# Finer-grained load waits at kernel start and before the feed-forward phase, with PE and vector work reordered at the phase boundary

A Trainium2 kernel in raw Bass, reviewed for correctness before it was run.

## The reference

~~~python
import numpy as np
import jax
import jax.numpy as jnp
def _softmax(x, axis=-1):
    return jax.nn.softmax(x, axis=axis)
def _gelu(x):
    return jax.nn.gelu(x, approximate=True)
def _silu(x):
    return jax.nn.silu(x)
def _sigmoid(x):
    return jax.nn.sigmoid(x)
def _layernorm(x, axis=-1, eps=1e-05):
    m = jnp.mean(x, axis=axis, keepdims=True)
    v = jnp.var(x, axis=axis, keepdims=True)
    return (x - m) / jnp.sqrt(v + eps)
def _scatter_add(tgt, idx, src, axis=0):
    return tgt.at[idx].add(src)
def _segment_sum(src, seg, n):
    return jax.ops.segment_sum(src, seg, n)
kernel_name = 'mk_decoder_postln_d1_seqx_r4_95dfd9'
def setup_inputs(seed: int=0):
    np.random.seed(seed)
    _w = jnp.asarray
    def _rec_inputs():
        import jax
        import jax.numpy as jnp
        _rk = jax.random.key(seed)
        x = -0.000125 + 0.9999 * jax.random.normal(jax.random.fold_in(_rk, 1), (16, 256, 512), jnp.float32)
        _lenS = 256 - jax.random.randint(jax.random.fold_in(_rk, 7), (16,), 0, max(1, 256 // 4) + 1, jnp.int32)
        _lenS2 = 256 - jax.random.randint(jax.random.fold_in(_rk, 8), (16,), 0, max(1, 256 // 4) + 1, jnp.int32)
        _ctx_2048P = jax.random.normal(jax.random.fold_in(_rk, 11), (16, 16, 512), jnp.float32)
        _ctx_2048c = jax.random.dirichlet(jax.random.fold_in(_rk, 511), 0.3 * jnp.ones((16,), jnp.float32), (16, 256))
        _ctx_2048t = jnp.einsum('bsk,bkd->bsd', _ctx_2048c, _ctx_2048P)
        _ctx_2048t = _ctx_2048t * jax.lax.rsqrt(jnp.mean(jnp.square(_ctx_2048t)) + 1e-12) * 0.953939
        ctx_2048 = -1.52775e-05 + 0.999936 * (_ctx_2048t + 0.3 * jax.random.normal(jax.random.fold_in(_rk, 611), (16, 256, 512), jnp.float32))
        return (x, ctx_2048)
    x, ctx_2048 = _rec_inputs()
    def _L0_attn_setup():
        import jax, jax.numpy as jnp
        import numpy as np
        DIM = 512
        H = 16
        D = DIM // H // 2
        LAYER_NUM = 12
        LAM_INIT = 0.8 - 0.6 * float(np.exp(-0.3 * LAYER_NUM))
        SCALE = D ** (-0.5)
        EPS = 1e-05
        def _split_qk(y, b, n):
            y = y.reshape(b, n, H, D, 2)
            y = y.transpose(0, 1, 4, 2, 3)
            return y.reshape(b, n, 2 * H, D)
        key = jax.random.key(seed)
        ks = jax.random.split(key, 10)
        B, N = (4, 1024)
        return {'x': jax.random.normal(ks[0], (B, N, DIM), dtype=jnp.float32), 'Wq': jax.random.normal(ks[1], (DIM, DIM), dtype=jnp.float32) * DIM ** (-0.5), 'Wk': jax.random.normal(ks[2], (DIM, DIM), dtype=jnp.float32) * DIM ** (-0.5), 'Wv': jax.random.normal(ks[3], (DIM, DIM), dtype=jnp.float32) * DIM ** (-0.5), 'Wo': jax.random.normal(ks[4], (DIM, DIM), dtype=jnp.float32) * DIM ** (-0.5), 'bo': jax.random.normal(ks[5], (DIM,), dtype=jnp.float32) * 0.01, 'lq1': jax.random.normal(ks[6], (D,), dtype=jnp.float32) * 0.1, 'lq2': jax.random.normal(ks[7], (D,), dtype=jnp.float32) * 0.1, 'lk1': jax.random.normal(ks[8], (D,), dtype=jnp.float32) * 0.1, 'lk2': jax.random.normal(ks[9], (D,), dtype=jnp.float32) * 0.1}
    _L0_attn_all = _L0_attn_setup()
    _L0_attn_in = {k: v for k, v in _L0_attn_all.items() if k in ('Wq', 'Wk', 'Wv', 'Wo', 'bo', 'lq1', 'lq2', 'lk1', 'lk2')}
    del _L0_attn_all
    def _L0_xattn_setup():
        import jax, jax.numpy as jnp
        import numpy as np
        NUM_HEADS = 16
        key = jax.random.key(seed)
        k1, k2, k3 = jax.random.split(key, 3)
        B, S, D = (4, 1024, 512)
        q = jax.random.normal(k1, (B, S, D), dtype=jnp.float32)
        k = jax.random.normal(k2, (B, S, D), dtype=jnp.float32)
        v = jax.random.normal(k3, (B, S, D), dtype=jnp.float32)
        decay = jnp.full((1, NUM_HEADS, 1), 0.9, dtype=jnp.float32)
        return {'q': q, 'k': k, 'v': v, 'decay': decay}
    _L0_xattn_all = _L0_xattn_setup()
    _L0_xattn_in = {k: v for k, v in _L0_xattn_all.items() if k in ('decay',)}
    del _L0_xattn_all
    def _L0_ffn_setup():
        import jax, jax.numpy as jnp
        import numpy as np
        DIM = 512
        HIDDEN = 2048
        GROUP = 64
        def _ternary_weight(w, group_size):
            wb = w.astype(jnp.bfloat16)
            wg = wb.reshape(-1, group_size)
            scale = jnp.clip(jnp.mean(jnp.abs(wg), axis=-1, keepdims=True), 1e-08, None)
            q = jnp.clip(jnp.round(wg / scale), -1.0, 1.0)
            qs = (q * scale).reshape(w.shape).astype(w.dtype)
            return w + jax.lax.stop_gradient(qs - w)
        def _rms_norm(x):
            eps = jnp.asarray(jnp.finfo(x.dtype).eps, x.dtype)
            ms = jnp.mean(jnp.square(x), axis=-1, keepdims=True)
            return x * jax.lax.rsqrt(ms + eps)
        key = jax.random.key(seed)
        k_x, k_fc, k_proj = jax.random.split(key, 3)
        x = jax.random.normal(k_x, (4, 1024, DIM), dtype=jnp.float32)
        W_fc = jax.random.normal(k_fc, (HIDDEN, DIM), dtype=jnp.float32) / np.sqrt(DIM)
        W_proj = jax.random.normal(k_proj, (DIM, HIDDEN), dtype=jnp.float32) / np.sqrt(HIDDEN)
        return {'x': x, 'W_fc': W_fc, 'W_proj': W_proj}
    _L0_ffn_all = _L0_ffn_setup()
    _L0_ffn_in = {k: v for k, v in _L0_ffn_all.items() if k in ('W_fc', 'W_proj')}
    del _L0_ffn_all
    return {'x': x, 'ctx_2048': ctx_2048, 'L0_attn_Wq': _L0_attn_in['Wq'], 'L0_attn_Wk': _L0_attn_in['Wk'], 'L0_attn_Wv': _L0_attn_in['Wv'], 'L0_attn_Wo': _L0_attn_in['Wo'], 'L0_attn_bo': _L0_attn_in['bo'], 'L0_attn_lq1': _L0_attn_in['lq1'], 'L0_attn_lq2': _L0_attn_in['lq2'], 'L0_attn_lk1': _L0_attn_in['lk1'], 'L0_attn_lk2': _L0_attn_in['lk2'], 'L0_xattn_decay': _L0_xattn_in['decay'], 'L0_ffn_W_fc': _L0_ffn_in['W_fc'], 'L0_ffn_W_proj': _L0_ffn_in['W_proj']}
def reference(x, ctx_2048, L0_attn_Wq, L0_attn_Wk, L0_attn_Wv, L0_attn_Wo, L0_attn_bo, L0_attn_lq1, L0_attn_lq2, L0_attn_lk1, L0_attn_lk2, L0_xattn_decay, L0_ffn_W_fc, L0_ffn_W_proj):
    import jax
    import jax.numpy as jnp
    def _L0_attn_ref(x, Wq, Wk, Wv, Wo, bo, lq1, lq2, lk1, lk2):
        import jax, jax.numpy as jnp
        import numpy as np
        DIM = 512
        H = 16
        D = DIM // H // 2
        LAYER_NUM = 12
        LAM_INIT = 0.8 - 0.6 * float(np.exp(-0.3 * LAYER_NUM))
        SCALE = D ** (-0.5)
        EPS = 1e-05
        def _split_qk(y, b, n):
            y = y.reshape(b, n, H, D, 2)
            y = y.transpose(0, 1, 4, 2, 3)
            return y.reshape(b, n, 2 * H, D)
        b, n, _ = x.shape
        q = _split_qk(x @ Wq.T, b, n) * SCALE
        k = _split_qk(x @ Wk.T, b, n)
        v = (x @ Wv.T).reshape(b, n, H, 2 * D).transpose(0, 2, 1, 3)
        att = jnp.einsum('bnqd,bnkd->bnqk', q, k)
        att = jnp.nan_to_num(att)
        att = jax.nn.softmax(att.astype(jnp.float32), axis=-1)
        lam = jnp.exp(jnp.sum(lq1 * lk1)) - jnp.exp(jnp.sum(lq2 * lk2)) + LAM_INIT
        diff = att[:, :, :H, :H] - lam * att[:, :, H:, H:]
        out = jnp.einsum('bnah,bhnd->bnad', diff, v)
        out = out * jax.lax.rsqrt(jnp.mean(out * out, axis=-1, keepdims=True) + EPS)
        out = out * (1.0 - LAM_INIT)
        out = out.reshape(b, n, DIM)
        return out @ Wo.T + bo
    def _L0_xattn_ref(q, k, v, decay):
        import jax, jax.numpy as jnp
        import numpy as np
        NUM_HEADS = 16
        B, S, D = q.shape
        H = NUM_HEADS
        hd = D // H
        qh = q.reshape(B, S, H, hd)
        kh = k.reshape(B, S, H, hd)
        vh = v.reshape(B, S, H, hd)
        kv = kh * vh
        kv_t = jnp.moveaxis(kv, 1, 0)
        d = decay
        def step(r, inc):
            r = d * r + inc
            return (r, r)
        r0 = jnp.zeros((B, H, hd), dtype=q.dtype)
        _, rs = jax.lax.scan(step, r0, kv_t)
        out = qh * jnp.moveaxis(rs, 0, 1)
        return out.reshape(B, S, D)
    def _L0_ffn_ref(x, W_fc, W_proj):
        import jax, jax.numpy as jnp
        import numpy as np
        DIM = 512
        HIDDEN = 2048
        GROUP = 64
        def _ternary_weight(w, group_size):
            wb = w.astype(jnp.bfloat16)
            wg = wb.reshape(-1, group_size)
            scale = jnp.clip(jnp.mean(jnp.abs(wg), axis=-1, keepdims=True), 1e-08, None)
            q = jnp.clip(jnp.round(wg / scale), -1.0, 1.0)
            qs = (q * scale).reshape(w.shape).astype(w.dtype)
            return w + jax.lax.stop_gradient(qs - w)
        def _rms_norm(x):
            eps = jnp.asarray(jnp.finfo(x.dtype).eps, x.dtype)
            ms = jnp.mean(jnp.square(x), axis=-1, keepdims=True)
            return x * jax.lax.rsqrt(ms + eps)
        w1 = _ternary_weight(W_fc, GROUP)
        h = jnp.einsum('bsd,hd->bsh', x, w1)
        h = jnp.square(jax.nn.relu(h))
        hn = _rms_norm(h)
        w2 = _ternary_weight(W_proj, GROUP)
        return jnp.einsum('bsh,dh->bsd', hn, w2)
    x = _layernorm(x + _L0_attn_ref(x, L0_attn_Wq, L0_attn_Wk, L0_attn_Wv, L0_attn_Wo, L0_attn_bo, L0_attn_lq1, L0_attn_lq2, L0_attn_lk1, L0_attn_lk2), axis=-1)
    x = _layernorm(x + _L0_xattn_ref(x, ctx_2048, ctx_2048, L0_xattn_decay), axis=-1)
    x = _layernorm(x + _L0_ffn_ref(x, L0_ffn_W_fc, L0_ffn_W_proj), axis=-1)
    return x
_drawn_inputs = setup_inputs
def setup_inputs(seed=0):
    import zlib
    import numpy as np
    out = dict(_drawn_inputs(seed))
    spreads = {'L0_xattn_decay': (0.8999999761581421, 0.2)}
    factors = {'L0_attn_bo': 6.385,
     'L0_attn_lq1': 64.0,
     'L0_attn_lq2': 8.0,
     'L0_attn_lk1': 64.0,
     'L0_attn_lk2': 7.782}
    for name, (base, spread) in spreads.items():
        noise = np.random.default_rng([zlib.crc32(name.encode()), seed]).standard_normal(out[name].shape)
        drawn = base * np.exp(spread * noise) if base else spread * noise
        out[name] = jnp.asarray(drawn.astype(out[name].dtype))
    for name, factor in factors.items():
        out[name] = (out[name] * factor).astype(out[name].dtype)
    return out
~~~

## The kernel before

This version passed the check below.

Parts that the change does not touch are left out, as marked.

~~~python
from contextlib import ExitStack
import concourse.bass as bass
from concourse import mybir
import numpy as np
F32 = mybir.dt.float32
F32R = mybir.dt.float32r
BF16 = mybir.dt.bfloat16
I32 = mybir.dt.int32
ALU = mybir.AluOpType
ACT = mybir.ActivationFunctionType
AX = mybir.AxisListType.X
P = 128
B, S, D = 16, 256, 512
T = B * S
SB = 512
NSB = T // SB
TT = SB // P
KC = D // P
H = 16
HD = D // H
QD = HD // 2
LANES = P // H
G = SB // LANES
HID = 2048
HC = HID // P
WGROUP = 64
FMAX = float(np.finfo(np.float32).max)
FEPS = float(np.finfo(np.float32).eps)
LN_EPS = 1e-5
LAM_INIT = 0.8 - 0.6 * float(np.exp(-0.3 * 12))
QSCALE = float(QD) ** -0.5
SCAN_SCALE = 2.0 ** -20
SCAN_CLAMP = 2.0 ** 59
SCAN_VAR_MAX = FMAX / D * SCAN_SCALE ** 2
RSQRT_MAGIC = 1597463007.0
RSQRT_STEPS = 10
def at(i, per, k):
    return i * per + k
def later(i):
    return not (isinstance(i, int) and i == 0)
def weight_columns(m, ap, stored):
    if m >= 2:
# ... lines 43 to 48 left out
def program(nc, x_in, ctx_in, wq, wk, wv, wo, bo, lq1, lq2, lk1, lk2, decay, w_fc, w_proj, out):
    x_t = x_in.rearrange("b s d -> (b s) d").rearrange("(i t p) d -> i p t d", i=NSB, p=P)
    ctx_t = ctx_in.rearrange("b s d -> (b s) d").rearrange("(i t p) d -> i p t d", i=NSB, p=P)
    out_t = out.rearrange("b s d -> (b s) d").rearrange("(i t p) d -> i p t d", i=NSB, p=P)
    fc_t = w_fc.rearrange("(i r p) d -> i p r d", i=NSB, p=P)
    proj_t = w_proj.rearrange("(b p) (i n) -> i p b n", p=P, i=NSB)
    q_scr = nc.dram_tensor("q_scr", [NSB, LANES, D, G], F32, kind="Internal").ap()
    k_scr = nc.dram_tensor("k_scr", [NSB, LANES, D, G], F32, kind="Internal").ap()
    v_scr = nc.dram_tensor("v_scr", [NSB, LANES, D, G], F32, kind="Internal").ap()
    d_scr = nc.dram_tensor("d_scr", [P, H * G], F32, kind="Internal").ap()
    o_scr = nc.dram_tensor("o_scr", [NSB, LANES, D, G], F32, kind="Internal").ap()
    wo_scr = nc.dram_tensor("wo_scr", [2, P, KC, D], F32, kind="Internal").ap()
    w1_scr = nc.dram_tensor("w1_scr", [P, KC, HID], F32, kind="Internal").ap()
    w2_scr = nc.dram_tensor("w2_scr", [P, HC, D], F32, kind="Internal").ap()
    with ExitStack() as stack:
        def sem(name):
            return stack.enter_context(nc.semaphore(name))
# ... lines 66 to 104 left out
        xtl = sb("x", "xtl", [P, KC, SB], F32R)
        xa = sb("x", "xa", [P, TT, D], F32)
        f_sb = sb("x", "f_sb", [P, 3, SB], F32)
        w_in = sb("x", "w_in", [P, 2 * D], F32)
# ... lines 109 to 119 left out
        diff = sb("c", "diff", [P, H, G], F32)
        o_sb = sb("c", "o_sb", [P, HD, G], F32)
        o_sq = sb("c", "o_sq", [P, 2, SB], F32)
        restart()
        w_raw = sb("y", "w_raw", [P, 4, KC, D], F32)
        wo_st = sb("z", "wo_st", [P, 2, KC, D], F32R)
        restart()
        woh = sb("x", "woh", [P, KC, D], F32R)
        wol = sb("x", "wol", [P, KC, D], F32R)
        ot = sb("x", "ot", [P, KC, SB], F32)
        oth = sb("x", "oth", [P, KC, SB], F32R)
        otl = sb("x", "otl", [P, KC, SB], F32R)
        xb = sb("x", "xb", [P, TT, D], F32)
        cx = sb("x", "cx", [P, TT, D], F32)
        kv = sb("x", "kv", [P, KC, SB], F32)
        x2n = sb("x", "x2n", [P, TT, D], F32)
        x2h = sb("x", "x2h", [P, KC, SB], F32R)
        x2l = sb("x", "x2l", [P, KC, SB], F32R)
        w1 = sb("y", "w1", [P, KC, HID], F32R)
        w2 = sb("z", "w2", [P, HC, D], F32R)
        bob = sb("x", "bob", [P, D], F32)
        r_sb = sb("c", "r_sb", [P, SB], F32)
        h_sb = sb("c", "h_sb", [P, 4, SB], F32)
        hh = sb("c", "hh", [P, 4, SB], F32R)
        hl = sb("c", "hl", [P, 4, SB], F32R)
        h_sq = sb("c", "h_sq", [P, SB], F32)
        h_acc = sb("c", "h_acc", [P, SB], F32)
        x2c = sb("c", "x2c", [P, TT, D], F32)
        res = sb("c", "res", [P, TT, D], F32)
        ps_f = stack.enter_context(nc.psum_tensor("ps_f", [P, 2, 512], F32))
        ps_s = stack.enter_context(nc.psum_tensor("ps_s", [P, 4, 512], F32))
        ps_o = stack.enter_context(nc.psum_tensor("ps_o", [P, 512], F32))
        ps_t = stack.enter_context(nc.psum_tensor("ps_t", [P, 512], F32))
        id_set = sem("id_set")
        const_ok = sem("const_ok")
        lam_ld, lam_step, lam_exp = sem("lam_ld"), sem("lam_step"), sem("lam_exp")
        wraw_ld, wtr_ps, wtr_hi, wtr_lo, wo_wr = (sem(n) for n in ("wraw_ld", "wtr_ps", "wtr_hi", "wtr_lo", "wo_wr"))
        zeroed = sem("zeroed")
        passed = sem("passed")
        xa_ld = sem("xa_ld")
        xt_ps = sem("xt_ps")
        xt_hi, xt_lo = sem("xt_hi"), sem("xt_lo")
        f_ps, f_ev = sem("f_ps"), sem("f_ev")
        f_wr = [sem(f"f_wr{n}") for n in range(3)]
        qbd_ld = sem("qbd_ld")
        k2_ld, v2_ld, dbd_ld = sem("k2_ld"), sem("v2_ld"), sem("dbd_ld")
        d_wr, o_wr = sem("d_wr"), sem("o_wr")
        s_ps = sem("s_ps")
        s_neg, s_y, s_max, s_cap = sem("s_neg"), sem("s_y"), sem("s_max"), sem("s_cap")
        s_sub, s_exp, s_sum = sem("s_sub"), sem("s_exp"), sem("s_sum")
        s_inv, s_lam, s_p2, s_diff = sem("s_inv"), sem("s_lam"), sem("s_p2"), sem("s_diff")
        av_ps = sem("av_ps")
        av_cp, av_sq = sem("av_cp"), sem("av_sq")
        o_red = sem("o_red")
        o_step = sem("o_step")
        o_done = sem("o_done")
        wt_ld = sem("wt_ld")
        wt_b = sem("wt_b")
        wt_step = sem("wt_step")
        wt_pn = sem("wt_pn")
        wt_q, wt_qs = sem("wt_q"), sem("wt_qs")
        wt_ps, wt_ev = sem("wt_ps"), sem("wt_ev")
        wt_wr = [sem(f"wt_wr{n}") for n in range(2)]
        wo_ld, bo_ld, dec_ld, w1_ld, w2_ld = (sem(n) for n in ("wo_ld", "bo_ld", "dec_ld", "w1_ld", "w2_ld"))
        ot_ld, xb_ld, cx_ld = sem("ot_ld"), sem("xb_ld"), sem("cx_ld")
        ot_hi, ot_lo = sem("ot_hi"), sem("ot_lo")
        xb_bias = sem("xb_bias")
        cx_ps, cx_sq = sem("cx_ps"), sem("cx_sq")
        scanned = sem("scanned")
        rs_ps = sem("rs_ps")
        op_ps = sem("op_ps")
        y_done, y_st = sem("y_done"), sem("y_st")
        n_step = sem("n_step")
# ... lines 193 to 208 left out
        O_STEPS = 2 + RSQRT_STEPS
        N_STEPS_LN = 2 + RSQRT_STEPS
        N_STEPS = 3 + RSQRT_STEPS
        M_STEPS = 1 + RSQRT_STEPS
# ... lines 213 to 215 left out
            step(nc.vector.tensor_scalar(y.bitcast(I32), x.bitcast(I32), -0.5, RSQRT_MAGIC, ALU.mult, ALU.add))
            for _ in range(3):
                step(nc.vector.tensor_tensor(t1, y, y, ALU.mult))
                step(nc.vector.scalar_tensor_tensor(out=t2, in0=t1, scalar=-0.5, in1=x, op0=ALU.mult, op1=ALU.mult))
                step(nc.vector.scalar_tensor_tensor(out=y, in0=t2, scalar=1.5, in1=y, op0=ALU.add, op1=ALU.mult))
        CUTS_2 = [0, 5, 10, 15, 20, 29, 33, 37, 42, 46, 51, 55, 60, 64]
        CUTS_1 = [0, 0, 0, 7, 13, 20, 26, 33, 39, 46, 52, 58, 64]
        CUTS_M = [0, 5, 10, 16, 21, 26, 32, 37, 42, 48, 53, 58, 64]
        W_FIRST = (7, 8)
        W_SECOND = (1, 2)
        def mix_bank(c):
            return ps_s[:, 0, :] if c % 2 == 0 else ps_o[:]
        def x_bank(t):
            return ps_t[:] if t % 2 == 0 else ps_f[:, 0, :]
        def proj_bank(i, t):
            return (ps_f[:, 0, :], ps_f[:, 1, :], ps_o[:])[t % 3] if not later(i) else ps_o[:]
        def x2_bank(i, t):
            return ps_t[:] if t % 2 == 0 else ps_o[:] if later(i) else ps_f[:, 1, :]
        def phase_a(eng, body):
            for i in range(3):
                body(i, i >= 2, i >= 1, False)
            with eng.Fori(3, NSB) as i:
                body(i, True, True, True)
        LAG = 3
        AT_CTX = [1, 2, 3, 4]
        AT_PROJ = [4, 5, 6, 7]
        AT_SCAN = [9, 10, 11, 12]
        def phase_b(eng, body):
            body(0, True, False)
            with eng.Fori(1, NSB - 1) as i:
                body(i, True, True)
            body(NSB - 1, False, True)
        block = stack.enter_context(nc.Block())
        @block.sync
        def _(sp):
            for m, w in enumerate((wq, wk, wv, wo)):
                sp.dma_start(w_raw[:, m, :, :], w.rearrange("(c p) d -> p c d", p=P)).then_inc(wraw_ld, 16)
            for n, l in enumerate((lq1, lk1, lq2, lk2)):
                sp.dma_start(lvec[:, n, :], l.rearrange("(a n) -> a n", a=1).to_broadcast([P, QD])).then_inc(lam_ld, 16)
            dec_v = decay.rearrange("a (k q) c -> q (a c) k", q=4)
            for q in range(4):
                sp.dma_start(dec[32 * q:32 * (q + 1), :], dec_v[q].to_broadcast([32, KC]),
                             allow_slow_non_contiguous=True).then_inc(dec_ld, 16)
            sp.dma_start(xa[:], x_t[0]).then_inc(xa_ld, 16)
            for part in range(2):
                sp.wait_ge(wtr_hi, 16)
                sp.wait_ge(wtr_lo, 16)
                sp.dma_start(wo_scr[part], wo_st[:, part, :, :].bitcast(F32)).then_inc(wo_wr, 16)
            def hold(*waits):
                for n, (signal, value) in enumerate(waits):
                    if n and not isinstance(value, int):
                        sp.sem_inc(passed, 1)
                    sp.wait_ge(signal, value)
            def f_written(i, chunks):
                return [(f_wr[n % 3], at(i, 64, 16 * (n // 3 + 1))) for n in chunks]
            def q_load(i, s):
                for t in range(LANES):
                    sp.dma_start(qbd[H * t:H * (t + 1), t, :, :],
                                 q_scr[i, t, s * 256:(s + 1) * 256, :].rearrange("(d a) g -> d a g", a=H)
                                 ).then_inc(qbd_ld, 16)
            def k2_load(i):
                sp.dma_start(k2[:], k_scr[i].rearrange("t (d h) g -> (t d) h g", h=2 * H)).then_inc(k2_ld, 16)
            def v2_load(i):
                hold(*([(av_ps, at(i, 4, 0))] if later(i) else []),
                     *f_written(i, (9, 10, 11)))
                sp.dma_start(v2[:], v_scr[i].rearrange("t (h e) g -> (t h) e g", e=HD)).then_inc(v2_ld, 16)
            def first_half_load(i):
                hold((s_ps, at(i, 4, 0)) if later(i) else (zeroed, 2), *f_written(i, (0, 1, 5, 6, 7)))
                k2_load(i)
                q_load(i, 0)
            def second_half_load(i):
                hold((s_ps, at(i, 4, 2)), *f_written(i, (2, 3)))
                q_load(i, 1)
            def diff_move(i):
                hold((s_diff, at(i, 2, 2)))
                sp.dma_start(d_scr, diff[:].rearrange("p h g -> p (h g)")).then_inc(d_wr, 16)
                hold((d_wr, at(i, 16, 16)))
                for t in range(LANES):
                    sp.dma_start(dbd[H * t:H * (t + 1), t, :, :],
                                 d_scr[H * t:H * (t + 1), :].rearrange("a (h g) -> h a g", g=G)
# ... lines 296 to 299 left out
            def w2_write(i):
                for r in range(2):
                    hold((wt_ev, at(i, 4, r + 3)))
                    sp.dma_start(w2_scr[:, bass.ds(i * 2 + r, 1), :],
                                 w_st[:, r:r + 1, :]).then_inc(wt_wr[r], 16)
            def body(i, do_2, do_1, do_o, last=False):
                if do_2:
                    v2_load(i - 2)
                if not later(i):
                    sp.dma_start(w_in[:].rearrange("p (r d) -> p r d", d=D), fc_t[i]).then_inc(wt_ld, 16)
                if not last:
                    hold((xt_ps, at(i, 4, 4)))
                    sp.dma_start(xa[:], x_t[i + 1]).then_inc(xa_ld, 16)
                if do_1:
                    first_half_load(i - 1)
# ... lines 315 to 331 left out
                body(i, i >= 2, i >= 1, False)
            with sp.Fori(3, NSB - 1) as i:
                body(i, True, True, True)
            body(NSB - 1, True, True, True, last=True)
            w2_write(NSB - 1)
            def ot_load(i):
                for c in range(KC):
                    sp.dma_start(ot[:, c, :].rearrange("p (t g) -> p t g", g=G),
                                 o_scr[i, :, c * P:(c + 1) * P, :].rearrange("t p g -> p t g")).then_inc(ot_ld, 16)
            def load_first(i):
                sp.dma_start(cx[:], ctx_t[i]).then_inc(cx_ld, 16)
                ot_load(i)
            hold((f_ps, at(NSB, 12, 0)), (wo_wr, 32), (o_wr, 16))
            load_first(0)
            sp.dma_start(woh[:].bitcast(F32), wo_scr[0]).then_inc(wo_ld, 16)
            sp.dma_start(wol[:].bitcast(F32), wo_scr[1]).then_inc(wo_ld, 16)
            hold(*f_written(NSB - 1, (9, 10, 11)), *((w, at(NSB, 32, 0)) for w in wt_wr))
            sp.dma_start(bob[:], bo.rearrange("(a n) -> a n", a=1).to_broadcast([P, D])).then_inc(bo_ld, 16)
            sp.dma_start(xb[:], x_t[0]).then_inc(xb_ld, 16)
            v2_load(NSB - 2)
            o_write(NSB - 3)
            first_half_load(NSB - 1)
            diff_move(NSB - 2)
            second_half_load(NSB - 1)
            v2_load(NSB - 1)
            diff_move(NSB - 1)
            hold((s_ps, at(NSB, 4, 0)))
            for half in (slice(0, 2), slice(2, 4)):
                sp.dma_start(w1[:, half, :].bitcast(F32), w1_scr[:, half, :]).then_inc(w1_ld, 16)
                if half.start == 0:
                    o_write(NSB - 2)
            hold((ot_hi, 1), (ot_lo, 1), (cx_ps, TT))
            load_first(1)
            hold((x2_done, TT))
            sp.dma_start(xb[:], x_t[1]).then_inc(xb_ld, 16)
            hold((av_ps, at(NSB, 4, 0)))
            sp.dma_start(w2[:].bitcast(F32), w2_scr).then_inc(w2_ld, 16)
            o_write(NSB - 1)
            def body_b(i, prep, fin):
                if fin:
                    hold((o2_done, at(i, TT, 0)))
                    sp.dma_start(out_t[i - 1], res[:]).then_inc(out_wr, 16)
                if prep:
                    hold((ot_hi, i + 2), (ot_lo, i + 2), (cx_ps, at(i, TT, 2 * TT)))
                    load_first(i + 2)
                    hold((x2_done, at(i, TT, 2 * TT)))
                    sp.dma_start(xb[:], x_t[i + 2]).then_inc(xb_ld, 16)
            body_b(0, True, False)
            with sp.Fori(1, NSB - 2) as i:
                body_b(i, True, True)
            body_b(NSB - 2, False, True)
            body_b(NSB - 1, False, True)
            hold((o2_done, at(NSB, TT, 0)))
            sp.dma_start(out_t[NSB - 1], res[:]).then_inc(out_wr, 16)
            sp.wait_ge(out_wr, 16 * NSB)
        @block.tensor
        def _(pe):
            pe.wait_ge(id_set, 2)
            pe.wait_ge(wraw_ld, 64)
            for n in range(16):
                if n >= 4:
                    pe.wait_ge(wtr_hi, n - 3)
                    pe.wait_ge(wtr_lo, n - 3)
                for c in range(KC):
                    last = nc.tensor.transpose(ps_s[:, n % 4, c * P:(c + 1) * P],
                                               w_raw[:, n // 4, c, (n % 4) * P:(n % 4 + 1) * P], ident[:])
                last.then_inc(wtr_ps, 1)
            pe.wait_ge(wtr_hi, 16)
            pe.wait_ge(wtr_lo, 16)
            def x_transpose(i, t):
                if t == 0:
                    pe.wait_ge(xa_ld, at(i, 16, 16))
                    if later(i):
                        pe.wait_ge(wt_ev, at(i - 1, 4, 2))
                elif t == 1:
                    if later(i):
                        pe.wait_ge(f_ev, at(i - 1, 12, 11))
                else:
                    pe.wait_ge(xt_hi, at(i, TT, t - 1))
                    pe.wait_ge(xt_lo, at(i, TT, t - 1))
                for k in range(KC):
                    last = nc.tensor.transpose(x_bank(t)[:, k * P:(k + 1) * P], xa[:, t, k * P:(k + 1) * P], ident[:])
                last.then_inc(xt_ps, 1)
            def project(i, n, beside):
                if n >= 2 or later(i):
                    pe.wait_ge(f_ev, at(i, 12, n - 1))
                if n == 0:
                    pe.wait_ge(xt_hi, at(i, TT, TT))
                    pe.wait_ge(xt_lo, at(i, TT, TT))
                cols = slice((n % 4) * P, (n % 4 + 1) * P)
                for k in range(KC):
                    for w, xx in ((wh, xth), (wh, xtl), (wl, xth)):
                        last = nc.tensor.matmul(ps_f[:, n % 2, :], w[:, n // 4, k, cols], xx[:, k, :],
                                                start=(k == 0 and xx is xth and w is wh),
                                                stop=(k == KC - 1 and w is wl))
                    if k == KC - 1:
                        last.then_inc(f_ps, 1)
                    beside(k)
            def scores(i, c, first, end):
                if first == 0:
                    if c % 2 == 0:
# ... lines 433 to 471 left out
            def w_transpose(i, u, r):
# ... lines 473 to 484 left out
                last.then_inc(wt_ps, 1)
            def woven_scores(i, half, first, end):
                for c in range(2):
                    a, b = max(first - 32 * c, 0), min(end - 32 * c, 32)
                    if a < b:
                        scores(i, 2 * half + c, a, b)
            def woven_mix(i, first, end):
                mix(i, first // 16, first % 16, (end - 1) % 16 + 1)
# ... lines 493 to 516 left out
            def ctx_transpose(i, t):
                if t == 0:
                    pe.wait_ge(cx_ld, at(i, 16, 16))
                    if not later(i):
                        pe.wait_ge(wt_ev, at(NSB, 4, 0))
                    elif not (isinstance(i, int) and i == 1):
                        pe.wait_ge(m_step, at(i - 2, M_STEPS, 1))
                else:
# ... lines 525 to 528 left out
            def out_project(i, t, beside=None):
                if t == 0:
                    pe.wait_ge(ot_hi, i + 1)
                    pe.wait_ge(ot_lo, i + 1)
                    if not later(i):
                        pe.wait_ge(wo_ld, 32)
                        pe.wait_ge(f_ev, at(NSB, 12, 0))
# ... lines 536 to 539 left out
                elif t == 3:
                    pe.wait_ge(y_done, 1)
                rows = slice(t * P, (t + 1) * P)
                for k in range(KC):
                    for a, w in ((oth, woh), (oth, wol), (otl, woh)):
                        last = nc.tensor.matmul(proj_bank(i, t), a[:, k, rows], w[:, k, :],
                                                start=(k == 0 and w is woh and a is oth),
                                                stop=(k == KC - 1 and a is otl))
                    if k == KC - 1:
                        last.then_inc(op_ps, 1)
                    if beside:
                        beside(k)
            def scan_transpose(i, t):
                if t == 0:
                    pe.wait_ge(cx_sq, at(i, TT, TT))
                    pe.wait_ge(scanned, at(i, 8, 8))
                else:
                    pe.wait_ge(z_done, at(i, TT, t))
                for k in range(KC):
                    last = nc.tensor.transpose(ps_t[:, k * P:(k + 1) * P], kv[:, k, t * P:(t + 1) * P], ident[:])
                last.then_inc(rs_ps, 1)
            def x2_transpose(i, t):
                bank = x2_bank(i, t)
                pe.wait_ge(x2_done, at(i, TT, TT))
                if t == 0:
                    pe.wait_ge(z_done, at(i, TT, TT))
                if t == 1:
                    pe.wait_ge(y_done, at(i, TT, TT))
                if t >= 2:
                    pe.wait_ge(xx_hi, at(i, TT, t - 1))
                    pe.wait_ge(xx_lo, at(i, TT, t - 1))
                for k in range(KC):
                    last = nc.tensor.transpose(bank[:, k * P:(k + 1) * P], x2n[:, t, k * P:(k + 1) * P], ident[:])
                last.then_inc(xx_ps, 1)
            def up(i, j):
                if j == 0:
                    pe.wait_ge(xx_hi, at(i, TT, TT))
                    pe.wait_ge(xx_lo, at(i, TT, TT))
                if j >= 2 or later(i):
                    pe.wait_ge(r_done, at(i, HC, j - 1))
                for k in range(KC):
                    for xx in (x2h, x2l):
                        last = nc.tensor.matmul(ps_f[:, j % 2, :], w1[:, k, j * P:(j + 1) * P], xx[:, k, :],
                                                start=(k == 0 and xx is x2h), stop=(k == KC - 1 and xx is x2l))
                last.then_inc(f1_ps, 1)
            def down(i, j):
                pe.wait_ge(hh_done, at(i, HC, j + 1))
                pe.wait_ge(hl_done, at(i, HC, j + 1))
                if j == 0 and later(i):
                    pe.wait_ge(f2_ev, at(i, TT, 0))
                for t in range(TT):
                    for a in (hh, hl):
                        last = nc.tensor.matmul(ps_s[:, t, :], a[:, j % 4, t * P:(t + 1) * P], w2[:, j, :],
                                                start=(j == 0 and a is hh), stop=(j == HC - 1 and a is hl))
                last.then_inc(f2_ps, 1)
            def mean_square(i):
                if not later(i):
                    pe.wait_ge(const_ok, 1)
                pe.wait_ge(ha_done, at(i, HC - 1, HC - 1))
                if isinstance(i, int) and i == NSB - 1:
                    pe.wait_ge(m_step, at(i, M_STEPS, 0))
                for t in range(TT):
                    last = nc.tensor.matmul(ps_t[:, t:t + 1], h_acc[:, t * P:(t + 1) * P], ones[:],
                                            start=True, stop=True)
                last.then_inc(ms_ps, 1)
            for n in range(5):
                scores(NSB - 2, 2, 6 * n, 6 * n + (8 if n == 4 else 6))
                if n < 2:
                    w_transpose(NSB - 1, 1, n)
                else:
                    ctx_transpose(0, n - 2)
            for t in range(2):
                out_project(0, t, lambda k: scores(NSB - 2, 3, 16 * t + 4 * k, 16 * t + 4 * (k + 1)))
            ctx_transpose(0, 3)
            for t in range(2, TT):
                out_project(0, t)
            for c in (0, 1):
                scores(NSB - 1, c, 0, G // 2)
            scan_transpose(0, 0)
            mix(NSB - 2, 0, 0, G // 4)
            scan_transpose(0, 1)
            mix(NSB - 2, 1, 0, G // 4)
            scan_transpose(0, 2)
            scores(NSB - 1, 2, 0, G // 2)
            scan_transpose(0, 3)
            scores(NSB - 1, 3, 0, G // 2)
            x2_transpose(0, 0)
            x2_transpose(0, 1)
            for c in (2, 3):
                mix(NSB - 2, c, 0, G // 4)
            x2_transpose(0, 2)
            x2_transpose(0, 3)
            for c in range(4):
                mix(NSB - 1, c, 0, G // 4)
            pe.wait_ge(w1_ld, 32)
            pe.wait_ge(w2_ld, 16)
            def body_b(i, prep, fin):
                for j in range(HC):
                    if j == HC - 1 and prep:
                        x2_transpose(i + 1, 0)
                        x2_transpose(i + 1, 1)
                    up(i, j)
                    if j == 0 and fin:
                        mean_square(i - 1)
                    if j >= LAG:
                        down(i, j - LAG)
                    if prep:
                        if j in AT_CTX:
                            ctx_transpose(i + 1, AT_CTX.index(j))
                        if j in AT_PROJ:
                            out_project(i + 1, AT_PROJ.index(j))
                        if j in AT_SCAN:
                            scan_transpose(i + 1, AT_SCAN.index(j))
                if prep:
                    x2_transpose(i + 1, 2)
                    x2_transpose(i + 1, 3)
                for j in range(HC - LAG, HC):
                    down(i, j)
            phase_b(pe, body_b)
            mean_square(NSB - 1)
        @block.scalar
        def _(act):
            act.wait_ge(lam_step, 2)
            nc.scalar.activation(lexp[:], lsum[:], ACT.Exp).then_inc(lam_exp, 1)
            for n in range(16):
                act.wait_ge(wtr_ps, n + 1)
                m, k = n // 4, n % 4
                for high, raw in zip(weight_columns(m, weight_part(m, k, wh, 0), True),
                                     weight_columns(m, ps_s[:, k, :], False)):
                    last = nc.scalar.activation(high, raw, ACT.Copy, scale=QSCALE if m == 0 else 1.0)
                last.then_inc(wtr_hi, 1)
            def x_upper(i, t):
                act.wait_ge(xt_ps, at(i, TT, t + 1))
# ... lines 673 to 818 left out
        def _(v):
# ... lines 820 to 824 left out
            for n in range(16):
                v.wait_ge(wtr_ps, n + 1)
                v.wait_ge(wtr_hi, n + 1)
                m, k = n // 4, n % 4
                for low, high, raw in zip(weight_columns(m, weight_part(m, k, wl, 1), True),
                                          weight_columns(m, weight_part(m, k, wh, 0), True),
                                          weight_columns(m, ps_s[:, k, :], False)):
                    last = nc.vector.scalar_tensor_tensor(out=low, in0=raw, scalar=QSCALE if m == 0 else 1.0,
                                                          in1=high.bitcast(F32), op0=ALU.mult, op1=ALU.subtract)
                last.then_inc(wtr_lo, 1)
            v.wait_ge(lam_exp, 1)
            nc.vector.tensor_tensor(lam[:], lexp[:, 0:1], lexp[:, 1:2], ALU.subtract).then_inc(lam_step, 1)
# ... lines 837 to 839 left out
            def x_lower(i, t):
                v.wait_ge(xt_ps, at(i, TT, t + 1))
                v.wait_ge(xt_hi, at(i, TT, t + 1))
                cols = slice(t * P, (t + 1) * P)
                nc.vector.tensor_tensor(xtl[:, :, cols], x_bank(t).rearrange("p (k t) -> p k t", k=KC),
                                        xth[:, :, cols].bitcast(F32), ALU.subtract).then_inc(xt_lo, 1)
# ... lines 846 to 862 left out
            def soft_second(i, c):
                s, gh = c // 2, c % 2
                groups = slice(gh * (G // 2), (gh + 1) * (G // 2))
                inv = row_inv[:, c % 2, :]
                v.wait_ge(s_exp, at(i, 4, c + 1))
# ... lines 868 to 960 left out
            def norm(i, sem_, per, first, ready, src, dst, done, eps=LN_EPS, scale=None, var_max=None):
# ... lines 962 to 972 left out
                rsqrt(step, ln_rs[:], ln_x[:], nt1[:, 0:TT], nt2[:, 0:TT])
                if scale is not None:
                    step(nc.vector.tensor_scalar(ln_rs[:], ln_rs[:], scale, None, ALU.mult))
                if var_max is not None:
                    step(nc.vector.scalar_tensor_tensor(out=ln_rs[:], in0=ln_x[:], scalar=var_max, in1=ln_rs[:],
                                                        op0=ALU.is_le, op1=ALU.mult))
# ... lines 979 to 981 left out
            def scan(i, chunks):
                v.wait_ge(cx_sq, at(i, TT, TT))
                for k in chunks:
                    for b in range(SB // S):
                        piece = kv[:, k, b * S:(b + 1) * S]
                        nc.vector.tensor_tensor_scan(out=piece, data0=dec[:, k:k + 1].to_broadcast([P, S]),
                                                     data1=piece, initial=0.0, op0=ALU.mult,
                                                     op1=ALU.add).then_inc(scanned, 1)
            def add_scan(i, t):
                v.wait_ge(rs_ps, at(i, TT, t + 1))
                if t == 0:
# ... lines 993 to 999 left out
                nc.vector.bn_stats(stats[:, t, :], xb[:, t, :]).then_inc(z_st, 1)
            def x2_norm(i):
                if later(i):
                    v.wait_ge(x2_cp, i)
                norm(i, n_step, 2 * N_STEPS, N_STEPS, z_st, xb, x2n, x2_done, eps=LN_EPS * SCAN_SCALE ** 2,
                     var_max=SCAN_VAR_MAX)
            def x2_lower(i, t):
                v.wait_ge(xx_ps, at(i, TT, t + 1))
                v.wait_ge(xx_hi, at(i, TT, t + 1))
                cols = slice(t * P, (t + 1) * P)
                nc.vector.tensor_tensor(x2l[:, :, cols], x2_bank(i, t).rearrange("p (k t) -> p k t", k=KC),
                                        x2h[:, :, cols].bitcast(F32), ALU.subtract).then_inc(xx_lo, 1)
# ... lines 1012 to 1020 left out
                def step(ins):
                    n[0] += 1
                    ins.then_inc(m_step, 1)
                    v.wait_ge(m_step, at(i, M_STEPS, n[0]))
                v.wait_ge(ms_ps, i + 1)
                step(nc.vector.tensor_scalar(h_ms[:], ps_t[:, 0:TT], 1.0 / HID, FEPS, ALU.mult, ALU.add))
                rsqrt(step, h_rs[:], h_ms[:], nt1[:, 0:TT], nt2[:, 0:TT])
                assert n[0] == M_STEPS
            def add_hidden(i, t):
                if t == 0:
                    v.wait_ge(x2_cp, i + 1)
                v.wait_ge(f2_ev, at(i, TT, t + 1))
                nc.vector.scalar_tensor_tensor(out=res[:, t, :], in0=res[:, t, :], scalar=h_rs[:, t:t + 1],
                                               in1=x2c[:, t, :], op0=ALU.mult, op1=ALU.add).then_inc(o1_done, 1)
                v.wait_ge(o1_done, at(i, TT, t + 1))
                nc.vector.bn_stats(stats[:, t, :], res[:, t, :]).then_inc(o1_st, 1)
            def out_norm(i):
                norm(i, m2_step, N_STEPS_LN, 0, o1_st, res, res, o2_done)
            def x1_norm(i):
                norm(i, n_step, 2 * N_STEPS, 0, y_st, xb, xb, x1_done, scale=SCAN_SCALE)
            v.wait_ge(dec_ld, 64)
            rms_scale(NSB - 3)
            out_lower(0)
            soft_first(NSB - 2, 2)
            add_projection(0, 0)
            soft_second(NSB - 2, 2)
            add_projection(0, 1)
            soft_first(NSB - 2, 3)
            soft_second(NSB - 2, 3)
            add_projection(0, 2)
            add_projection(0, 3)
            x1_norm(0)
            for c in (0, 1):
                soft_first(NSB - 1, c)
                soft_second(NSB - 1, c)
                scan(0, (2 * c, 2 * c + 1))
            add_scan(0, 0)
            square_sum(NSB - 2, 0)
            add_scan(0, 1)
            square_sum(NSB - 2, 1)
            add_scan(0, 2)
            soft_first(NSB - 1, 2)
            add_scan(0, 3)
            x2_norm(0)
            soft_first(NSB - 1, 3)
            soft_second(NSB - 1, 2)
            soft_second(NSB - 1, 3)
            x2_lower(0, 0)
            x2_lower(0, 1)
            square_sum(NSB - 2, 2)
            square_sum(NSB - 2, 3)
            rms_scale(NSB - 2)
            x2_lower(0, 2)
            x2_lower(0, 3)
            for c in range(4):
                square_sum(NSB - 1, c)
            rms_scale(NSB - 1)
            def body_b(i, prep, fin):
                for j in range(HC):
                    if j == HC - 1 and prep:
                        x2_lower(i + 1, 0)
                        x2_lower(i + 1, 1)
                    hidden_lower(i, j)
                    if fin:
                        if j == 0:
                            hidden_rms(i - 1)
                        if j in (1, 2):
                            add_hidden(i - 1, 2 * j - 2)
                            add_hidden(i - 1, 2 * j - 1)
                        if j == 4:
                            out_norm(i - 1)
                    if prep:
                        if j == 3:
                            out_lower(i + 1)
                        if j in AT_PROJ:
                            add_projection(i + 1, AT_PROJ.index(j))
                        if j in (6, 7):
                            scan(i + 1, range(2 * j - 12, 2 * j - 10))
                        if j == 8:
                            x1_norm(i + 1)
                        if j in AT_SCAN:
                            add_scan(i + 1, AT_SCAN.index(j))
                        if j == 12:
                            x2_norm(i + 1)
                if prep:
                    x2_lower(i + 1, 2)
# ... lines 1107 to 1113 left out
        def _(pool):
# ... lines 1115 to 1118 left out
            nc.gpsimd.memset(ones[:], 1.0).then_inc(const_ok, 1)
            pool.wait_ge(wtr_ps, 16)
            nc.gpsimd.memset(qbd[:], 0.0).then_inc(zeroed, 1)
            pool.wait_ge(wo_wr, 32)
            nc.gpsimd.memset(dbd[:], 0.0).then_inc(zeroed, 1)
            def body(i, do_2, do_1, do_o):
# ... lines 1125 to 1159 left out
INPUTS = ["x", "ctx_2048", "L0_attn_Wq", "L0_attn_Wk", "L0_attn_Wv", "L0_attn_Wo", "L0_attn_bo", "L0_attn_lq1",
          "L0_attn_lq2", "L0_attn_lk1", "L0_attn_lk2", "L0_xattn_decay", "L0_ffn_W_fc", "L0_ffn_W_proj"]
def kernel(**inputs):
# ... lines 1163 to 1166 left out
    for name in INPUTS:
        a = np.ascontiguousarray(inputs[name])
        arrays[f"in_{name}"] = a
        args.append(nc.dram_tensor(f"in_{name}", a.shape, mybir.dt.from_np(a.dtype), kind="ExternalInput").ap())
    out = nc.dram_tensor("out_y", (B, S, D), F32, kind="ExternalOutput").ap()
# ... lines 1172 to 1175 left out
~~~

## The change

The change shortens the serial stretches at the start of the kernel and at the hand-over from attention to the feed-forward phase. Each raw weight matrix gets its own load semaphore so its transposes start when that matrix lands, and the first `xa` load is issued earlier. The `w2` load is split in two, and the waits on `w1` and `w2` move to the first matmuls that use them. On the tensor and vector engines the scan transposes and `add_scan` steps are grouped and interleaved with pieces of the last block's scores, so the path to `x2_norm` is shorter.

~~~diff
--- before.py
+++ after.py
@@ -152,9 +152,10 @@
         ps_t = stack.enter_context(nc.psum_tensor("ps_t", [P, 512], F32))
         id_set = sem("id_set")
         const_ok = sem("const_ok")
         lam_ld, lam_step, lam_exp = sem("lam_ld"), sem("lam_step"), sem("lam_exp")
-        wraw_ld, wtr_ps, wtr_hi, wtr_lo, wo_wr = (sem(n) for n in ("wraw_ld", "wtr_ps", "wtr_hi", "wtr_lo", "wo_wr"))
+        wraw_ld = [sem(f"wraw_ld{m}") for m in range(4)]
+        wtr_ps, wtr_hi, wtr_lo, wo_wr = (sem(n) for n in ("wtr_ps", "wtr_hi", "wtr_lo", "wo_wr"))
         zeroed = sem("zeroed")
         passed = sem("passed")
         xa_ld = sem("xa_ld")
         xt_ps = sem("xt_ps")
@@ -248,16 +249,17 @@
         block = stack.enter_context(nc.Block())
         @block.sync
         def _(sp):
             for m, w in enumerate((wq, wk, wv, wo)):
-                sp.dma_start(w_raw[:, m, :, :], w.rearrange("(c p) d -> p c d", p=P)).then_inc(wraw_ld, 16)
+                sp.dma_start(w_raw[:, m, :, :], w.rearrange("(c p) d -> p c d", p=P)).then_inc(wraw_ld[m], 16)
+                if m == 1:
+                    sp.dma_start(xa[:], x_t[0]).then_inc(xa_ld, 16)
             for n, l in enumerate((lq1, lk1, lq2, lk2)):
                 sp.dma_start(lvec[:, n, :], l.rearrange("(a n) -> a n", a=1).to_broadcast([P, QD])).then_inc(lam_ld, 16)
             dec_v = decay.rearrange("a (k q) c -> q (a c) k", q=4)
             for q in range(4):
                 sp.dma_start(dec[32 * q:32 * (q + 1), :], dec_v[q].to_broadcast([32, KC]),
                              allow_slow_non_contiguous=True).then_inc(dec_ld, 16)
-            sp.dma_start(xa[:], x_t[0]).then_inc(xa_ld, 16)
             for part in range(2):
                 sp.wait_ge(wtr_hi, 16)
                 sp.wait_ge(wtr_lo, 16)
                 sp.dma_start(wo_scr[part], wo_st[:, part, :, :].bitcast(F32)).then_inc(wo_wr, 16)
@@ -364,9 +366,10 @@
             load_first(1)
             hold((x2_done, TT))
             sp.dma_start(xb[:], x_t[1]).then_inc(xb_ld, 16)
             hold((av_ps, at(NSB, 4, 0)))
-            sp.dma_start(w2[:].bitcast(F32), w2_scr).then_inc(w2_ld, 16)
+            for half in (slice(0, HC // 2), slice(HC // 2, HC)):
+                sp.dma_start(w2[:, half, :].bitcast(F32), w2_scr[:, half, :]).then_inc(w2_ld, 16)
             o_write(NSB - 1)
             def body_b(i, prep, fin):
                 if fin:
                     hold((o2_done, at(i, TT, 0)))
@@ -386,10 +389,11 @@
             sp.wait_ge(out_wr, 16 * NSB)
         @block.tensor
         def _(pe):
             pe.wait_ge(id_set, 2)
-            pe.wait_ge(wraw_ld, 64)
             for n in range(16):
+                if n % 4 == 0:
+                    pe.wait_ge(wraw_ld[n // 4], 16)
                 if n >= 4:
                     pe.wait_ge(wtr_hi, n - 3)
                     pe.wait_ge(wtr_lo, n - 3)
                 for c in range(KC):
@@ -572,8 +576,10 @@
                     last = nc.tensor.transpose(bank[:, k * P:(k + 1) * P], x2n[:, t, k * P:(k + 1) * P], ident[:])
                 last.then_inc(xx_ps, 1)
             def up(i, j):
                 if j == 0:
+                    if not later(i):
+                        pe.wait_ge(w1_ld, 32)
                     pe.wait_ge(xx_hi, at(i, TT, TT))
                     pe.wait_ge(xx_lo, at(i, TT, TT))
                 if j >= 2 or later(i):
                     pe.wait_ge(r_done, at(i, HC, j - 1))
@@ -586,8 +592,10 @@
                 pe.wait_ge(hh_done, at(i, HC, j + 1))
                 pe.wait_ge(hl_done, at(i, HC, j + 1))
                 if j == 0 and later(i):
                     pe.wait_ge(f2_ev, at(i, TT, 0))
+                if not later(i) and j % (HC // 2) == 0:
+                    pe.wait_ge(w2_ld, 16 + 16 * (j // (HC // 2)))
                 for t in range(TT):
                     for a in (hh, hl):
                         last = nc.tensor.matmul(ps_s[:, t, :], a[:, j % 4, t * P:(t + 1) * P], w2[:, j, :],
                                                 start=(j == 0 and a is hh), stop=(j == HC - 1 and a is hl))
@@ -614,15 +622,13 @@
             for t in range(2, TT):
                 out_project(0, t)
             for c in (0, 1):
                 scores(NSB - 1, c, 0, G // 2)
-            scan_transpose(0, 0)
             mix(NSB - 2, 0, 0, G // 4)
-            scan_transpose(0, 1)
             mix(NSB - 2, 1, 0, G // 4)
-            scan_transpose(0, 2)
-            scores(NSB - 1, 2, 0, G // 2)
-            scan_transpose(0, 3)
+            for t in range(TT):
+                scan_transpose(0, t)
+                scores(NSB - 1, 2, 8 * t, 8 * (t + 1))
             scores(NSB - 1, 3, 0, G // 2)
             x2_transpose(0, 0)
             x2_transpose(0, 1)
             for c in (2, 3):
@@ -630,10 +636,8 @@
             x2_transpose(0, 2)
             x2_transpose(0, 3)
             for c in range(4):
                 mix(NSB - 1, c, 0, G // 4)
-            pe.wait_ge(w1_ld, 32)
-            pe.wait_ge(w2_ld, 16)
             def body_b(i, prep, fin):
                 for j in range(HC):
                     if j == HC - 1 and prep:
                         x2_transpose(i + 1, 0)
@@ -1053,16 +1057,14 @@
             for c in (0, 1):
                 soft_first(NSB - 1, c)
                 soft_second(NSB - 1, c)
                 scan(0, (2 * c, 2 * c + 1))
-            add_scan(0, 0)
             square_sum(NSB - 2, 0)
-            add_scan(0, 1)
             square_sum(NSB - 2, 1)
-            add_scan(0, 2)
+            for t in range(TT):
+                add_scan(0, t)
+            x2_norm(0)
             soft_first(NSB - 1, 2)
-            add_scan(0, 3)
-            x2_norm(0)
             soft_first(NSB - 1, 3)
             soft_second(NSB - 1, 2)
             soft_second(NSB - 1, 3)
             x2_lower(0, 0)
~~~

## The check

The check is the build for the chip, then a run in the instruction-level simulator with its race detector on. The run must end, and the outputs must be finite and agree with the reference within bounds. The ways it can end:

A. it passes
B. a data race: two accesses to the same memory (SBUF, PSUM or DRAM) that nothing orders, a PSUM bank conflict among them
C. a semaphore race: a wait that different increments can meet, or an increment or clear that is not ordered with a wait and can change what the wait sees
D. deadlock or hang: instructions wait on each other for ever, whether the build finds the cycle, the simulator stops, or the run times out
E. NaN or inf turns up in an output or on the way
F. wrong values: finite, but they differ from the reference by more than the check allows
G. a read of memory that was never written or still holds another tile's data, or an access out of bounds
H. the build refuses the kernel: no space, an operand or instruction that the hardware rules do not allow, or a check of the builder such as low-precision accumulation
I. the chip stops the program with an error

## The review, before the run

**`w2` load (least trusted).** The sync engine issues two DMAs back to back: `sp.dma_start(w2[:, half, :].bitcast(F32), w2_scr[:, half, :]).then_inc(w2_ld, 16)`. No wait stands between them, and both add to the one semaphore `w2_ld`. With `HC = 16`, `down(0, 0)` waits for 16 and `down(0, 8)` waits for 32.

The wait for 32 needs both DMAs and is sound. The wait for 16 is meant to say that blocks 0–7 have landed, but nothing ties it to the first DMA.

Each half is 128 × 8 × 512 × 4 bytes, or 2 MiB, spread over 128 partitions. The Trainium skill's DMA page says a DMA's 16 counts come from engines that finish independently, that one issuing engine's DMAs do not complete in FIFO order, and that two in-flight DMAs should not share a semaphore. Nine counts from the first half and seven from the second make 16 while part of blocks 0–7 is still old bytes. The second DMA's 16 alone would also do.

`down(0, 0)` then reads `w2[:, 0, :]` with no other ordering. The old code waited on `w2_ld` only at its full total.

The visible code elsewhere keeps the opposite discipline. `w1_ld` is waited at 32, `wo_ld` at 32 and `dec_ld` at 64. `f_wr` and `wt_wr` are split per slot because waits there name single DMAs. This same change splits `wraw_ld` into four. `w2_ld` is the only visible semaphore with an intermediate wait and two unordered increments. A race detector should report the wait as one that either increment can meet; attributing it to the read of `w2` is the alternative.

**Raw weights.** `wraw_ld[m]` gets one increment of 16, and PE waits for 16 at n = 0, 4, 8, 12 before reading `w_raw[:, n // 4, ...]`. Safe.

**`xa` first load.** There was no wait before it in the old position either, so it was already concurrent with the weight work. `x_transpose(0, 0)` waits for `xa_ld` at 16, and the next load waits for `xt_ps`. Safe.

**`w1` wait.** `up(0, 0)` waits for `w1_ld` at 32, the full total of two DMAs. `later(0)` is false, so the wait is emitted in `body_b(0, ...)`, and later trips follow in PE order. The first `w1` load still sits after `diff_move(NSB - 1)` and after the hold on `s_ps`, so that chain into the reused regions stays.

**PSUM at `up` and `down` for block 0.** `ps_f` is covered by the `xx_hi` and `xx_lo` waits at TT, since DVE runs `add_projection` before `x2_lower`. `ps_s` is covered by `hh_done` and `hl_done`, which follow the attention evacuations in ACT and DVE order.

**PE reorder.** The order scores 0, 1, mix 0, 1, scores 2, 3 is unchanged. Scores 2 now comes as 0–8, 8–16, 16–24 and 24–32, which covers `G // 2 = 32` exactly, and other calls already use partial ranges. The scan transposes use `ps_t`; t ≥ 1 still waits for `z_done` at t.

**DVE reorder and deadlock.** `square_sum(NSB - 2, 0)` and `(…, 1)` need mix 0 and 1, which PE now issues before any scan transpose. `add_scan(0, t)` needs `rs_ps` t+1, and `scan_transpose(0, t+1)` needs only `add_scan(0, t)`. `soft_first(NSB - 1, 2)` follows `x2_norm`, and scores 2 needs nothing from it. No cycle appears. The ACT program is mostly not shown, but the old order already needed mix outputs 0 and 1 evacuated before the exponentials of chunk 2.

**`w2` timing against deadlock.** The load waits for all mixes, which PE issues before `body_b(0)`. Both waits can be met.

**Shapes and numerics.** The halves `0:8` and `8:16` cover `w2`. The arithmetic is unchanged.

Chances: A 14%, B 8%, C 70%, D 4%, E 1%, F 1%, G 1%, H 1%, I 0%.

Forecast: C

## The result

The version failed with a semaphore race.

~~~text
SemaphoreRace: PE (I-2737) waits for semaphore $162 w2_ld >= 16, which can be met by SP (I-618) (incremented it to 16) and also by SP (I-619) (incremented it to 32): on hardware the wait may pass after either.
~~~

## The repair

A later version passed the same check. Against the failing version:

~~~diff
--- before.py
+++ after.py
@@ -175,19 +175,20 @@
         o_step = sem("o_step")
         o_done = sem("o_done")
         wt_ld = sem("wt_ld")
         wt_b = sem("wt_b")
         wt_step = sem("wt_step")
         wt_pn = sem("wt_pn")
         wt_q, wt_qs = sem("wt_q"), sem("wt_qs")
         wt_ps, wt_ev = sem("wt_ps"), sem("wt_ev")
         wt_wr = [sem(f"wt_wr{n}") for n in range(2)]
-        wo_ld, bo_ld, dec_ld, w1_ld, w2_ld = (sem(n) for n in ("wo_ld", "bo_ld", "dec_ld", "w1_ld", "w2_ld"))
+        wo_ld, bo_ld, dec_ld, w1_ld = (sem(n) for n in ("wo_ld", "bo_ld", "dec_ld", "w1_ld"))
+        w2_ld = [sem(f"w2_ld{n}") for n in range(2)]
         ot_ld, xb_ld, cx_ld = sem("ot_ld"), sem("xb_ld"), sem("cx_ld")
         ot_hi, ot_lo = sem("ot_hi"), sem("ot_lo")
         xb_bias = sem("xb_bias")
         cx_ps, cx_sq = sem("cx_ps"), sem("cx_sq")
         scanned = sem("scanned")
         rs_ps = sem("rs_ps")
         op_ps = sem("op_ps")
         y_done, y_st = sem("y_done"), sem("y_st")
         n_step = sem("n_step")
@@ -362,19 +363,19 @@
                 sp.dma_start(w1[:, half, :].bitcast(F32), w1_scr[:, half, :]).then_inc(w1_ld, 16)
                 if half.start == 0:
                     o_write(NSB - 2)
             hold((ot_hi, 1), (ot_lo, 1), (cx_ps, TT))
             load_first(1)
             hold((x2_done, TT))
             sp.dma_start(xb[:], x_t[1]).then_inc(xb_ld, 16)
             hold((av_ps, at(NSB, 4, 0)))
             for half in (slice(0, HC // 2), slice(HC // 2, HC)):
-                sp.dma_start(w2[:, half, :].bitcast(F32), w2_scr[:, half, :]).then_inc(w2_ld, 16)
+                sp.dma_start(w2[:, half, :].bitcast(F32), w2_scr[:, half, :]).then_inc(w2_ld[half.start > 0], 16)
             o_write(NSB - 1)
             def body_b(i, prep, fin):
                 if fin:
                     hold((o2_done, at(i, TT, 0)))
                     sp.dma_start(out_t[i - 1], res[:]).then_inc(out_wr, 16)
                 if prep:
                     hold((ot_hi, i + 2), (ot_lo, i + 2), (cx_ps, at(i, TT, 2 * TT)))
                     load_first(i + 2)
                     hold((x2_done, at(i, TT, 2 * TT)))
@@ -588,19 +589,19 @@
                         last = nc.tensor.matmul(ps_f[:, j % 2, :], w1[:, k, j * P:(j + 1) * P], xx[:, k, :],
                                                 start=(k == 0 and xx is x2h), stop=(k == KC - 1 and xx is x2l))
                 last.then_inc(f1_ps, 1)
             def down(i, j):
                 pe.wait_ge(hh_done, at(i, HC, j + 1))
                 pe.wait_ge(hl_done, at(i, HC, j + 1))
                 if j == 0 and later(i):
                     pe.wait_ge(f2_ev, at(i, TT, 0))
                 if not later(i) and j % (HC // 2) == 0:
-                    pe.wait_ge(w2_ld, 16 + 16 * (j // (HC // 2)))
+                    pe.wait_ge(w2_ld[j // (HC // 2)], 16)
                 for t in range(TT):
                     for a in (hh, hl):
                         last = nc.tensor.matmul(ps_s[:, t, :], a[:, j % 4, t * P:(t + 1) * P], w2[:, j, :],
                                                 start=(j == 0 and a is hh), stop=(j == HC - 1 and a is hl))
                 last.then_inc(f2_ps, 1)
             def mean_square(i):
                 if not later(i):
                     pe.wait_ge(const_ok, 1)
                 pe.wait_ge(ha_done, at(i, HC - 1, HC - 1))
~~~

## Why

**The fault.** The change split the `w2` load into two DMAs and kept one semaphore for both:

`for half in (slice(0, HC // 2), slice(HC // 2, HC)):`
`sp.dma_start(w2[:, half, :].bitcast(F32), w2_scr[:, half, :]).then_inc(w2_ld, 16)`

The sync engine issues the second DMA without waiting for the first. The reader was changed as well:

`if not later(i) and j % (HC // 2) == 0:`
`pe.wait_ge(w2_ld, 16 + 16 * (j // (HC // 2)))`

`HC` is 2048 / 128 = 16, so the condition holds for block 0 at j = 0 and j = 8. The thresholds are 16 + 16·0 = 16 and 16 + 16·1 = 32.

The threshold 32 is the sum of every increment of `w2_ld` in the printed code, so it can only be met once both halves have landed. The threshold 16 is half of that sum, and the checker reports that either DMA can meet it. A mixture, such as 9 counts from the first and 7 from the second, also reaches it.

**The message.** The two SP increments it names, I-618 "(incremented it to 16)" and I-619 "(incremented it to 32)", are the two passes of the `half` loop. They are the only printed increments of `w2_ld`. The PE wait I-2737 asks for `w2_ld >= 16`. Only the wait in `down(0, 0)` has that value, because the old `pe.wait_ge(w2_ld, 16)` before `body_b` was deleted.

In the simulated run the first half was counted first. The checker objects because nothing in the program forces that order.

**Why the earlier version passed.** It loaded all of `w2` with one DMA and waited for its 16. One increment and one wait leave no ambiguity.

**The repair.** `w2_ld` becomes a list of two semaphores. The load signals `w2_ld[half.start > 0]`, which is index 0 for the first half and 1 for the second. `down` waits with `pe.wait_ge(w2_ld[j // (HC // 2)], 16)`.

Each semaphore now receives one increment of 16 from one DMA. The wait at j = 0 therefore means that blocks 0–7 have landed, and the wait at j = 8 means that blocks 8–15 have. This is a cure and not a silencing, since the wait now names the transfer that writes the bytes the matmul reads. All three changed places (declaration, increment, wait) belong to it, and the repair changes nothing else.

The rest of the change stayed in the version that passed: the per-matrix `wraw_ld` semaphores, the earlier `xa` load, the moved `w1_ld` wait, and the reordering on the tensor and vector engines. The two `w1` loads still share `w1_ld`, and their only printed wait is for the total, 32. That pattern passed.

A smaller edit would be to wait for 32 at j = 0 on the single semaphore. It should remove the ambiguity but would give up starting on the first half early. Not run.

**Not settled.** The run stopped at the semaphore race. It does not show whether the read of `w2` in `down(0, 0)` would also have been reported as a data race. It also does not show whether any value would have come out wrong.

## On a chip

It could do harm on a chip: `down(0, 0)` to `down(0, 7)` could multiply by old bytes in `w2` and give wrong values for block 0. This rests on the Trainium skill's page "DMA: Bandwidth & Descriptors", which says that DMAs from one issuing engine need not complete in order, and that stale partitions were seen when two in-flight DMAs shared a semaphore. Whether the loads are slow enough here for it to happen is not shown.

## The review in hindsight

The review found the fault and forecast its letter. The deciding step was to compare the lower threshold with the increments in flight: "The wait for 16 is meant to say that blocks 0–7 have landed, but nothing ties it to the first DMA." It separated that wait from the one for 32, which it rightly called sound.

It then set `w2_ld` beside the waits that use full totals (`w1_ld`, `wo_ld`, `dec_ld`) and beside the semaphores split per slot (`f_wr`, `wt_wr`). That showed the new wait departing from the pattern of those semaphores.

It also chose between the two plausible reports, a semaphore race on the wait and a data race on `w2`, and put the weight on the one that came. The other parts of the change that it closed as safe were kept by the version that passed. No flaw that bears on the outcome shows in its reasoning.

## What to carry to other kernels

When a load is split into several DMAs so that a consumer can start early, check each wait against the count its semaphore reaches once every increment that may be in flight has landed. A threshold below that count does not say which of the DMAs in flight has landed, even when one engine issues them in order. Give each piece its own semaphore, or wait for the full total. Splitting one DMA on a semaphore that was sound before can bring this fault in.
